# A change to a kernel

A Trainium2 kernel in raw Bass. Each change is traced through the code before it is run; then its result is given, and at the end why.

## The inputs

From the reference program:

~~~python
kernel_name = 'mk_decoder_postln_d1_seqx_r8_7f6edc'
~~~

The reference program's inputs, by name, type and shape:

~~~text
x: float32 [8, 256, 128]
ctx_1024: float32 [8, 512, 128]
L0_attn_W_DKV: float32 [128, 32]
L0_attn_W_UK: float32 [32, 128]
L0_attn_W_UV: float32 [32, 128]
L0_attn_W_UQ: float32 [128, 128]
L0_attn_W_O: float32 [128, 128]
L0_xattn_w_q: float32 [128, 128]
L0_xattn_w_k: float32 [128, 128]
L0_xattn_w_v: float32 [128, 128]
L0_xattn_w_o: float32 [128, 128]
L0_ffn_Wg: float32 [128, 8]
L0_ffn_W1: float32 [8, 128, 256]
L0_ffn_W2: float32 [8, 256, 128]
~~~

## The kernel

This version passes the check below.

~~~python
from contextlib import ExitStack
import concourse.bass as bass
from concourse import mybir
F32 = mybir.dt.float32
F32R = mybir.dt.float32r
BF16 = mybir.dt.bfloat16
ALU = mybir.AluOpType
ACT = mybir.ActivationFunctionType
AX = mybir.AxisListType
P = 128
B, T, D = 8, 256, 128
TC = 512
H, HD = 16, 8
E, HID = 8, 256
QT = T // P
NT = B * QT
SCALE = float(HD) ** -0.5
LN_EPS = 1e-5
TOPW_EPS = 1e-8
GATE = 17
MASKED = -1e30
KV = 512
VW = 32
ROW_M = 4 * HD
class Phase:
    def __init__(self, n, causal, keys, batches_per_step, ahead, item0, unit0, bank0, step0, batch0):
        self.n, self.causal, self.keys = n, causal, keys
        self.KC = keys // P
        self.bps = batches_per_step
        self.ahead = ahead
        self.G = 4 * batches_per_step
        self.S = B // batches_per_step
        self.UH = 2 if causal else 1
        self.UN = 4 // self.UH
        self.MB = 4 if causal else 8
        self.item0, self.unit0, self.bank0, self.step0, self.batch0 = item0, unit0, bank0, step0, batch0
        self.qcols = T * batches_per_step
        self.slots = 4
        self.at = {"K": (0, 3), "Q": (1, 1), "V": (4, 3)} if causal else {"K": (0, 1), "Q": (3, 1), "V": (2, 3)}
        self.q_lead = 1 if causal else 2
        self.load_at = [(2, 3), (3, 3), (5, 3), (7, 3)] if causal else [(1, 1), (2, 1), (3, 1), (3, 3)]
        self.x_before = {}
    def item(self, i, j):
        return i * self.G + (self.item0 + j)
    def units(self, i, j):
        return i * (self.G * self.UN) + (self.unit0 + j * self.UN)
    def banks(self, i, j):
        return i * (self.G * self.MB) + (self.bank0 + j * self.MB)
    def later(self, i, j, less, main, nxt):
        t = j + self.ahead - less
        if t < self.G:
            return (self, i, t) if main else None
        if nxt is self:
            return self, i, t
        if nxt is not None and j + nxt.ahead - less >= self.G:
            return nxt, 0, j + nxt.ahead - less - self.G
        return None
    def earlier(self, i, j, back, main, prev):
        if j >= back:
            return (self, i, j - back) if main else None
        if prev is self:
            return self, i, j - back
        return (prev, prev.S - 1, j - back + prev.G) if prev else None
    def events(self, i, j, hh, main, nxt, prev):
        ev = []
        if hh == 0:
            t = self.earlier(i, j, 2, main, prev)
            if t:
                ev.append(("U_T",) + t)
        if hh == 1:
            t = self.later(i, j, 1, main, nxt)
            if t:
                ev.append(("max_T",) + t)
        if nxt is self:
            for name in ("K", "Q", "V"):
                lead = self.q_lead if name == "Q" else 1
                if (j, hh) == self.at[name] and not (isinstance(i, int) and i + lead >= self.S):
                    ev.append((name, nxt, i, lead))
        elif nxt:
            for name in ("K", "Q", "V"):
                if (j, hh) == self.at[name]:
                    ev.append((name, nxt, 0, 0))
            if (j, hh) == (4, 1):
                ev.append(("Q", nxt, 0, 1))
        for after, slot, name in ((2, 3, "ctx_T"), (3, 2, "out_proj"), (4, 3, "x_T")):
            t = self.earlier(i, j, after, main, prev)
            if t and hh == slot and t[2] % 4 == 3:
                ev.append((name,) + t)
        return ev
    def count(self, i, main, nxt, prev):
        return sum(len(self.events(i, j, hh, main, nxt, prev)) for j in range(self.G) for hh in range(4))
    def x_start(self, i):
        if isinstance(i, int):
            return self.x_before[i]
        full = self.x_before[2] - self.x_before[1]
        return i * full + (self.x_before[1] - full)
    def slots_of_step(self, i, main, nxt, prev):
        x, n = self.x_start(i), 0
        for j in range(self.G):
            for hh in range(4):
                evs = []
                for ev in self.events(i, j, hh, main, nxt, prev):
                    evs.append(ev + (x + n,))
                    n += 1
                yield j, hh, evs
def run_steps(eng, first, second, step):
    step(first, -1, False, first, None)
    step(first, 0, True, first, None)
    with eng.Fori(1, first.S - 1) as i:
        step(first, i, True, first, first)
    step(first, first.S - 1, True, second, first)
    step(second, 0, True, second, first)
    with eng.Fori(1, second.S - 2) as i:
        step(second, i, True, second, second)
    step(second, second.S - 2, True, second, second)
    step(second, second.S - 1, True, None, second)
    step(second, second.S, False, None, second)
def count_events(first, second, x):
    for ph, other in ((first, None), (second, first)):
        for i in range(-1 if ph is first else 0, ph.S + (ph is second)):
            ph.x_before[i] = x
            nxt = ph if i < ph.S - 1 else second if ph is first else None
            x += ph.count(i, 0 <= i < ph.S, nxt, None if i < 0 else ph if i > 0 else other)
    return x
def run_blocks(eng, block):
    block(0)
    with eng.Fori(1, 4) as tb:
        block(tb)
def wait(eng, sem, value):
    if not isinstance(value, int) or value > 0:
        eng.wait_ge(sem, value)
def decoder_layer(nc, x_tok_d, kvT_d, wdkvT_d, wuk_d, wuv_d, self_wq_d, self_wo_d,
                  cross_wq_d, cross_wk_d, cross_wv_d, cross_wo_d, wg_d, w1_d, w2_d, out_d):
    SELF = Phase(0, True, T, 2, 3, 0, 0, 0, 0, 0)
    items, units, banks = B * 4, B * 4 * SELF.UN, B * 4 * SELF.MB
    CROSS = Phase(1, False, TC, 1, 2, items, units, banks, SELF.S, B)
    XN = count_events(SELF, CROSS, 1)
    ALL_UNITS, ALL_BANKS = units + B * 4 * CROSS.UN, banks + B * 4 * CROSS.MB
    ctx = ExitStack()
    with ctx:
        def sb(name, shape, dt=F32):
            return ctx.enter_context(nc.sbuf_tensor(name, shape, dt))
        def pb(name, shape):
            return ctx.enter_context(nc.psum_tensor(name, shape, F32))
        def sem(name):
            return ctx.enter_context(nc.semaphore(name))
        x_tok = sb("x_tok", [P, NT, D])
        xT = sb("xT", [P, B * T])
        kvT = sb("kvT", [P, KV])
        w_self = sb("w_self", [P, 4, D])
        w_cross = sb("w_cross", [P, 4, D])
        w_lat = sb("w_lat", [32, 3, D])
        w_gate = sb("w_gate", [P, E])
        w1 = sb("w1", [P, E, HID])
        w2 = sb("w2", [P, E, 2, D])
        ident = sb("ident", [P, P])
        ident_b = sb("ident_b", [P, P], BF16)
        mask_b = sb("mask_b", [P, P], BF16)
        k_parts = sb("k_parts", [P, 2, KV], F32R)
        q_parts = sb("q_parts", [P, 2, KV], F32R)
        k_stack = sb("k_stack", [P, 8192], F32R)
        q_stack = sb("q_stack", [P, 8192], F32R)
        probs = sb("probs", [P, 2, 4096])
        v_new = sb("v_new", [P, KV // P, D])
        v_aug = sb("v_aug", [P, KV // P, H, VW])
        mx = sb("mx", [P, 2, QT, 4])
        mx_row = sb("mx_row", [4, 2, T], F32R)
        u_sb = sb("u_sb", [P, T])
        rden = sb("rden", [P, QT, 4])
        ctxn = sb("ctxn", [P, QT, D])
        ctxT = sb("ctxT", [P, T])
        y_sb = sb("y_sb", [P, 4, D])
        xn = sb("xn", [P, QT, D])
        stats = sb("stats", [P, 4, 6])
        mv = sb("mv", [P, 4, 2])
        rstd = sb("rstd", [P, 4])
        minus_half = sb("minus_half", [P, 4])
        relu = sb("relu", [P, 2, 2, 512])
        act2 = sb("act2", [P, 2, 2, 512])
        lg_sb = sb("lg_sb", [E, 512])
        lmax = sb("lmax", [P, 4])
        lsub = sb("lsub", [P, 4, E])
        lexp = sb("lexp", [P, 4, E])
        lsum = sb("lsum", [P, 4])
        lrec = sb("lrec", [P, 4])
        gp = sb("gp", [P, 4, 2 * E])
        top = sb("top", [P, 4, E])
        rest = sb("rest", [P, 4, 2 * E])
        comb = sb("comb", [P, 4, E])
        acc = sb("acc", [P, 4, D])
        res = sb("res", [P, 4, D])
        ps_s = pb("ps_s", [P, 2, 1024])
        ps_m = pb("ps_m", [P, 2, 512])
        ps_u = pb("ps_u", [P, 512])
        ps_x = pb("ps_x", [P, 512])
        k_scr = [nc.dram_tensor("k_scr_s", (SELF.S, 4, P, KV), F32).ap(),
                 nc.dram_tensor("k_scr_c", (CROSS.S, 4, P, KV), F32).ap()]
        q_scr = [nc.dram_tensor("q_scr_s", (SELF.S, 4, P, SELF.qcols), F32).ap(),
                 nc.dram_tensor("q_scr_c", (CROSS.S, 4, P, CROSS.qcols), F32).ap()]
        kv_loaded = sem("kv_loaded")
        taken = sem("taken")
        x_loaded = sem("x_loaded")
        lat_loaded = sem("lat_loaded")
        w_loaded = sem("w_loaded")
        ffn_loaded = sem("ffn_loaded")
        init_done = sem("init_done")
        q_stack_zero = sem("q_stack_zero")
        const_done = sem("const_done")
        qk_done = sem("qk_done")
        exp_done = sem("exp_done")
        masked = sem("masked")
        max_done = sem("max_done")
        max_read = sem("max_read")
        q_row_zero = sem("q_row_zero")
        mx_loaded = [sem(f"mx_loaded{p}") for p in range(2)]
        pv_done = sem("pv_done")
        u_read = sem("u_read")
        x_full = sem("x_full")
        x_read = sem("x_read")
        k_hi, q_hi = sem("k_hi"), sem("q_hi")
        k_spilled, q_spilled = sem("k_spilled"), sem("q_spilled")
        stack_loaded = [[sem(f"stack{n}_{s}") for s in range(ph.slots)] for n, ph in enumerate((SELF, CROSS))]
        v_spread = sem("v_spread")
        rden_done = sem("rden_done")
        ln_chain = sem("ln_chain")
        mv_ready = sem("mv_ready")
        rstd_chain = sem("rstd_chain")
        x_new = sem("x_new")
        lg_done, lg_read, lt_done, lt_sub, lt_exp = (sem("lg_done"), sem("lg_read"), sem("lt_done"),
                                                     sem("lt_sub"), sem("lt_exp"))
        gate_chain = sem("gate_chain")
        h_done, relu_done, sq_done = sem("h_done"), sem("relu_done"), sem("sq_done")
        y_done, acc_chain = sem("y_done"), sem("acc_chain")
        fin_chain, fin_mv, fin_rstd = sem("fin_chain"), sem("fin_mv"), sem("fin_rstd")
        fin_done = sem("fin_done")
        stored = sem("stored")
        def apart(eng):
            eng.sem_inc(taken, 1)
        W = {SELF: w_self, CROSS: w_cross}
        def k_view(ph, slot_item, hh):
            n = (4 * slot_item + hh) * ph.keys
            return k_stack[:, n:n + ph.keys]
        def q_view(ph, slot_item, hh, q0=0, q1=T):
            n = (4 * slot_item + hh) * T
            return q_stack[:, n + q0:n + q1]
        block = ctx.enter_context(nc.Block())
        @block.sync
        def _(sp):
            sp.dma_start(w_lat[:, 0, :], wdkvT_d).then_inc(lat_loaded, 16)
            sp.dma_start(w_lat[:, 1, :], wuk_d).then_inc(lat_loaded, 16)
            sp.dma_start(w_lat[:, 2, :], wuv_d).then_inc(lat_loaded, 16)
            sp.dma_start(kvT[:, :], kvT_d[0]).then_inc(kv_loaded, 16)
            def step(ph, i, main, nxt, prev):
                for j, hh, evs in ph.slots_of_step(i, main, nxt, prev):
                    for name, eph, ei, arg, x in evs:
                        if name == "max_T":
                            sp.wait_ge(x_read, x + 1)
                            c = (arg % eph.G) * 4 * T
                            sp.dma_start(q_stack[ROW_M:ROW_M + 1, c:c + 4 * T].bitcast(F32),
                                         mx_row[:, arg % 2, :].bitcast(F32)).then_inc(mx_loaded[arg % 2], 16)
                        if name in ("K", "Q"):
                            sp.wait_ge(x_read, x + 1)
                            apart(sp)
                            scr = (k_scr if name == "K" else q_scr)[eph.n][ei + arg]
                            parts, cols = (k_parts, KV) if name == "K" else (q_parts, eph.qcols)
                            order = "(rep hl) p k -> rep p hl k" if name == "K" else "(hl rep) p k -> rep p hl k"
                            dst = scr.rearrange(order, rep=2)
                            for rep in range(2):
                                sp.dma_start(dst[rep], parts[:, :, 0:cols].bitcast(F32))\
                                  .then_inc(k_spilled if name == "K" else q_spilled, 16)
                        if name == "V" and not (eph is CROSS and isinstance(ei, int) and ei + arg == CROSS.S - 1):
                            sp.wait_ge(x_full, x + 1)
                            apart(sp)
                            sp.dma_start(kvT[:, :], kvT_d[ei + (arg + eph.step0 + 1)]).then_inc(kv_loaded, 16)
                    if nxt and (j, hh) in ph.load_at:
                        slot = ph.load_at.index((j, hh))
                        nph, ni = (ph, i + 1) if nxt is ph else (nxt, 0)
                        if main:
                            sp.wait_ge(qk_done, ph.units(i, (slot + 1) * (ph.G // ph.slots)))
                            apart(sp)
                        elif slot == 0:
                            sp.wait_ge(const_done, 1)
                            sp.wait_ge(q_stack_zero, 1)
                        if slot == 0:
                            sp.wait_ge(k_spilled, (i + (2 + ph.step0)) * 32)
                            sp.wait_ge(q_spilled, (i + (2 + ph.step0)) * 32)
                            apart(sp)
                        for scr, stack, width in ((k_scr, k_stack, nph.keys), (q_scr, q_stack, T)):
                            if nph is SELF:
                                bb, h0 = slot // 2, (slot % 2) * 8
                                cols = 8 * width
                                src = scr[0][ni].rearrange("r (d h) k -> (r d) h k", d=HD)\
                                    [:, h0:h0 + 8, bb * width:(bb + 1) * width]
                            else:
                                cols = 4 * width
                                src = scr[1][ni, :, 32 * slot:32 * slot + 32, :]\
                                    .rearrange("r (d h) k -> r d (h k)", d=HD)
                            sp.dma_start(stack[0:4 * HD, slot * cols:(slot + 1) * cols].bitcast(F32), src)\
                              .then_inc(stack_loaded[nph.n][slot], 16)
            run_steps(sp, SELF, CROSS, step)
            out_v = out_d.rearrange("(b t p) d -> b p t d", t=4, p=P)
            with sp.Fori(0, 4) as tb:
                sp.wait_ge(fin_done, tb * 4 + 4)
                apart(sp)
                sp.dma_start(out_v[tb], res[:, :, :]).then_inc(stored, 16)
            sp.wait_ge(stored, 16 * 4)
        @block.gpsimd
        def _(pool):
            pool.memset(ident[:, :], 0.0).then_inc(init_done, 1)
            pool.memset(ident_b[:, :], 0.0).then_inc(init_done, 1)
            pool.memset(mask_b[:, :], 0.0).then_inc(init_done, 1)
            pool.memset(k_stack[:, :].bitcast(F32), 0.0).then_inc(init_done, 1)
            pool.memset(v_aug[:, :, :, :].rearrange("p a b c -> p (a b c)"), 0.0).then_inc(init_done, 1)
            pool.wait_ge(init_done, 5)
            for m in (ident, ident_b):
                pool.affine_select(out=m[:, :], in_=m[:, :], compare_op=ALU.not_equal, fill=1.0, base=0,
                                   pattern=[[-1, P]], channel_multiplier=1).then_inc(init_done, 1)
            pool.affine_select(out=mask_b[:, :], in_=mask_b[:, :], compare_op=ALU.is_ge, fill=MASKED, base=0,
                               pattern=[[-1, P]], channel_multiplier=1).then_inc(init_done, 1)
            pool.memset(v_aug[:, :, :, HD:HD + 1].rearrange("p a b c -> p (a b c)"), 1.0).then_inc(init_done, 1)
            pool.memset(gp[:, :, E:2 * E], -1.0).then_inc(init_done, 1)
            pool.memset(minus_half[:, :], -0.5).then_inc(init_done, 1)
            pool.wait_ge(init_done, 11)
            pool.memset(k_stack[ROW_M:ROW_M + 1, :].bitcast(F32), -1.0).then_inc(init_done, 1)
            pool.wait_ge(init_done, 12)
            pool.memset(top[:, :, :], -1.0).then_inc(const_done, 1)
            def normalise(y, out, tiles, chain, base, done):
                apart(pool)
                pool.tensor_scalar(rstd[:, 0:tiles], mv[:, 0:tiles, 1], LN_EPS, 1.0, ALU.add, ALU.mult)\
                    .then_inc(chain, 1)
                pool.wait_ge(chain, base + 1)
                pool.tensor_tensor(rstd[:, 0:tiles], rstd[:, 0:tiles], minus_half[:, 0:tiles], ALU.pow)\
                    .then_inc(chain, 1)
                pool.wait_ge(chain, base + 2)
                apart(pool)
                for t in range(tiles):
                    pool.tensor_scalar(out[:, t, :], y[:, t, :], mv[:, t, 0:1], rstd[:, t:t + 1],
                                       ALU.subtract, ALU.mult).then_inc(done, 1)
            def step(ph, i, main, nxt, prev):
                for j in range(ph.G):
                    w = ph.item(i, j)
                    if j == 0 and main:
                        pool.wait_ge(x_read, ph.x_start(i))
                        wait(pool, pv_done, w)
                        apart(pool)
                        pool.tensor_scalar(v_aug[:, :, :, 0:HD],
                                           v_new[:, :, :].rearrange("p c (h d) -> p c h d", d=HD),
                                           1.0, 0.0, ALU.mult, ALU.add).then_inc(v_spread, 1)
                        pool.wait_ge(v_spread, i + (ph.step0 + 1))
                    if main and ph.causal:
                        pool.wait_ge(exp_done, ph.units(i, j + 1))
                        apart(pool)
                        pr = probs[:, j % 2, 0:2048].rearrange("p (b q) -> p b q", q=256)[:, :, 0:P]
                        pool.affine_select(out=pr, in_=pr, compare_op=ALU.is_ge, fill=0.0, base=0,
                                           pattern=[[0, 8], [1, P]], channel_multiplier=-1)\
                            .then_inc(masked, 1)
                    if main:
                        pool.wait_ge(qk_done, ph.units(i, j + 1))
                        apart(pool)
                        if ph.causal:
                            pool.wait_ge(masked, w + 1)
                            apart(pool)
                        c = j * 4 * T
                        pool.memset(q_stack[ROW_M:ROW_M + 1, c:c + 4 * T].bitcast(F32), 0.0).then_inc(q_row_zero, 1)
                        pool.wait_ge(q_row_zero, w + 1)
                    last = ph.earlier(i, j, 3, main, prev)
                    if last and last[2] % 4 == 3:
                        bph, bi, bj = last
                        bn = bi * bph.bps + (bph.batch0 + bj // 4)
                        pool.wait_ge(mv_ready, bn + 1)
                        normalise(y_sb, xn, QT, rstd_chain, bn * 2, x_new)
                        pool.wait_ge(x_new, bn * QT + QT)
            run_steps(pool, SELF, CROSS, step)
            def block_(tb):
                for e in range(E):
                    n = tb * (2 * E) + 2 * e
                    for c in range(2):
                        pool.wait_ge(relu_done, n + (c + 1))
                        wait(pool, y_done, tb * E + (e - 1))
                        pool.tensor_tensor(act2[:, e % 2, c, :], relu[:, e % 2, c, :], relu[:, e % 2, c, :],
                                           ALU.mult).then_inc(sq_done, 1)
                pool.wait_ge(fin_mv, tb * 4 + 4)
                wait(pool, stored, tb * 16)
                normalise(acc, res, 4, fin_rstd, tb * 2, fin_done)
            run_blocks(pool, block_)
        @block.scalar
        def _(act):
            def copy(out, in_):
                return nc.scalar.activation(out, in_, ACT.Copy)
            act.dma_start(w_self[:, 0, :], self_wq_d).then_inc(w_loaded, 16)
            act.dma_start(w_self[:, 3, :], self_wo_d).then_inc(w_loaded, 16)
            act.dma_start(x_tok[:, :, :], x_tok_d.rearrange("(t p) d -> p t d", p=P)).then_inc(x_loaded, 16)
            for n, d in enumerate((cross_wq_d, cross_wk_d, cross_wv_d, cross_wo_d)):
                act.dma_start(w_cross[:, n, :], d).then_inc(w_loaded, 16)
            act.dma_start(w_gate[:, :], wg_d).then_inc(ffn_loaded, 16)
            act.dma_start(w1[:, :, :], w1_d).then_inc(ffn_loaded, 16)
            act.dma_start(w2[:, :, :, :], w2_d).then_inc(ffn_loaded, 16)
            act.wait_ge(x_full, 1)
            copy(w_self[:, 1:3, :].rearrange("p a b -> p (a b)"), ps_x[:, 0:2 * D]).then_inc(x_read, 1)
            def step(ph, i, main, nxt, prev):
                for j, hh, evs in ph.slots_of_step(i, main, nxt, prev):
                    w = ph.item(i, j)
                    if hh == 0 and ph.earlier(i, j, 2, main, prev):
                        act.wait_ge(pv_done, w - 1)
                        copy(u_sb[:, :], ps_u[:, 0:T]).then_inc(u_read, 1)
                    if main and hh % ph.UH == 0:
                        u = hh // ph.UH
                        act.wait_ge(qk_done, ph.units(i, j) + (u + 1))
                        if hh == 0:
                            wait(act, pv_done, w - 1)
                        if ph.causal:
                            nc.scalar.activation(
                                probs[:, j % 2, u * 1024:u * 1024 + 1024]
                                .rearrange("p (h c) -> p h c", h=2)[:, :, 0:384],
                                ps_s[:, u % 2, :].rearrange("p (h c) -> p h c", h=2)[:, :, 0:384],
                                ACT.Exp, scale=SCALE).then_inc(exp_done, 1)
                        else:
                            nc.scalar.activation(probs[:, j % 2, hh * 1024:hh * 1024 + 1024], ps_s[:, u % 2, :],
                                                 ACT.Exp, scale=SCALE).then_inc(exp_done, 1)
                    for name, eph, ei, arg, x in evs:
                        if name in ("max_T", "K", "Q", "V", "ctx_T", "x_T"):
                            act.wait_ge(x_full, x + 1)
                        if name == "max_T":
                            copy(mx_row[:, arg % 2, :], ps_x[0:4, 0:T]).then_inc(x_read, 1)
                        if name == "K":
                            copy(k_parts[:, 0, :], ps_x[:, 0:KV]).then_inc(k_hi, 1)
                        if name == "Q":
                            wait(act, q_spilled, ei * 32 + 32 * (arg + eph.step0))
                            copy(q_parts[:, 0, 0:eph.qcols], ps_x[:, 0:eph.qcols]).then_inc(q_hi, 1)
                        if name == "V":
                            wait(act, v_spread, ei + (arg + eph.step0))
                            copy(v_new[:, :, :].rearrange("p c n -> p (c n)"), ps_x[:, 0:KV]).then_inc(x_read, 1)
                        if name == "ctx_T":
                            copy(ctxT[:, :], ps_x[:, 0:T]).then_inc(x_read, 1)
                        if name == "x_T":
                            b = ei * eph.bps + arg // 4
                            copy(x_tok[:, bass.ds(b * QT, QT), :], xn[:, :, :])
                            copy(xT[:, bass.ds(b * T, T)], ps_x[:, 0:T]).then_inc(x_read, 1)
            run_steps(act, SELF, CROSS, step)
            def block_(tb):
                act.wait_ge(lg_done, tb + 1)
                wait(act, lt_done, tb)
                copy(lg_sb[:, :], ps_x[0:E, 0:512]).then_inc(lg_read, 1)
                for e in range(E):
                    if e == 1:
                        act.wait_ge(lt_sub, tb + 1)
                        nc.scalar.activation(lexp[:, :, :], lsub[:, :, :], ACT.Exp).then_inc(lt_exp, 1)
                    for c in range(2):
                        n = tb * (2 * E) + (2 * e + c)
                        act.wait_ge(h_done, n + 1)
                        wait(act, sq_done, n - 3)
                        nc.scalar.activation(relu[:, e % 2, c, :], ps_s[:, e % 2, 512 * c:512 * c + 512],
                                             ACT.Relu).then_inc(relu_done, 1)
            run_blocks(act, block_)
        @block.vector
        def _(dve):
            v = nc.vector
            v.memset(q_stack[:, :].bitcast(F32), 0.0).then_inc(q_stack_zero, 1)
            dve.wait_ge(x_loaded, 16)
            def moments(y, tiles, chain, base, done):
                for t in range(tiles):
                    v.bn_stats(stats[:, t, :], y[:, t, :]).then_inc(chain, 1)
                dve.wait_ge(chain, base + tiles)
                apart(dve)
                for t in range(tiles):
                    done(t, v.bn_aggr(mv[:, t, :], stats[:, t, :]))
            def step(ph, i, main, nxt, prev):
                for j, hh, evs in ph.slots_of_step(i, main, nxt, prev):
                    t_item = ph.later(i, j, 0, main, nxt)
                    if t_item:
                        tph, ti, tj = t_item
                        if tph.causal:
                            dve.wait_ge(max_done, tph.banks(ti, tj) + (hh + 1))
                            v.tensor_reduce(out=mx[:, tj % 2, 0, hh:hh + 1], in_=ps_m[:, hh % 2, 0:P],
                                            axis=AX.X, op=ALU.max)
                            v.tensor_reduce(out=mx[:, tj % 2, 1, hh:hh + 1], in_=ps_m[:, hh % 2, P:3 * P],
                                            axis=AX.X, op=ALU.max).then_inc(max_read, 1)
                        else:
                            for t in range(QT):
                                dve.wait_ge(max_done, tph.banks(ti, tj) + (2 * hh + t + 1))
                                v.tensor_reduce(out=mx[:, tj % 2, t, hh:hh + 1], in_=ps_m[:, t, :],
                                                axis=AX.X, op=ALU.max).then_inc(max_read, 1)
                    for name, eph, ei, arg, x in evs:
                        if name in ("K", "Q"):
                            dve.wait_ge(k_hi if name == "K" else q_hi, ei + (arg + eph.step0 + 1))
                            parts, cols = (k_parts, KV) if name == "K" else (q_parts, eph.qcols)
                            v.tensor_tensor(parts[:, 1, 0:cols], ps_x[:, 0:cols],
                                            parts[:, 0, 0:cols].bitcast(F32), ALU.subtract).then_inc(x_read, 1)
                        if name == "U_T":
                            dve.wait_ge(x_full, x + 1)
                            g = arg % 4
                            u = ps_x[:, 0:T].rearrange("p (t h c) -> p t h c", t=QT, c=VW)
                            v.reciprocal(rden[:, :, :], u[:, :, :, HD]).then_inc(rden_done, 1)
                            dve.wait_ge(rden_done, eph.item(ei, arg) + 1)
                            o = ctxn[:, :, 32 * g:32 * g + 32].rearrange("p t (h c) -> p t h c", c=HD)
                            v.tensor_tensor(o, u[:, :, :, 0:HD],
                                            rden[:, :, :, None].broadcast_to([P, QT, 4, HD]),
                                            ALU.mult).then_inc(x_read, 1)
                        if name == "out_proj":
                            dve.wait_ge(x_full, x + 1)
                            b = ei * eph.bps + arg // 4
                            bn = ei * eph.bps + (eph.batch0 + arg // 4)
                            wait(dve, x_new, bn * QT)
                            v.tensor_tensor(y_sb[:, 0:QT, :],
                                            ps_x[:, 0:T].rearrange("p (t d) -> p t d", t=QT),
                                            x_tok[:, bass.ds(b * QT, QT), :], ALU.add).then_inc(x_read, 1)
                            dve.wait_ge(x_read, x + 1)
                            def done(t, ins):
                                if t == QT - 1:
                                    ins.then_inc(mv_ready, 1)
                            moments(y_sb, QT, ln_chain, bn * QT, done)
            run_steps(dve, SELF, CROSS, step)
            def block_(tb):
                g0 = tb * GATE
                def link(ins, n):
                    ins.then_inc(gate_chain, 1)
                    dve.wait_ge(gate_chain, g0 + n)
                    apart(dve)
                def acc_expert(e):
                    dve.wait_ge(y_done, tb * E + (e + 1))
                    for t in range(4):
                        src = x_tok[:, bass.ds(tb * 4 + t, 1), :].rearrange("p a d -> p (a d)") if e == 0 \
                            else acc[:, t, :]
                        v.scalar_tensor_tensor(acc[:, t, :], ps_m[:, e % 2, t * D:(t + 1) * D],
                                               comb[:, t, e:e + 1], src, op0=ALU.mult, op1=ALU.add)\
                            .then_inc(acc_chain, 1)
                dve.wait_ge(lt_done, tb + 1)
                lt = ps_u[:, 0:4 * E].rearrange("p (t e) -> p t e", t=4)
                link(v.tensor_reduce(out=lmax[:, :], in_=lt, axis=AX.X, op=ALU.max), 1)
                v.tensor_tensor(lsub[:, :, :], lt, lmax[:, :, None].broadcast_to([P, 4, E]),
                                ALU.subtract).then_inc(lt_sub, 1)
                dve.wait_ge(lt_exp, tb + 1)
                link(v.tensor_reduce(out=lsum[:, :], in_=lexp[:, :, :], axis=AX.X, op=ALU.add), 2)
                link(v.reciprocal(lrec[:, :], lsum[:, :]), 3)
                link(v.tensor_tensor(gp[:, :, 0:E], lexp[:, :, :], lrec[:, :, None].broadcast_to([P, 4, E]),
                                     ALU.mult), 4)
                for t in range(4):
                    v.max(out=rest[:, t, 0:E], in_=gp[:, t, 0:E]).then_inc(gate_chain, 1)
                dve.wait_ge(gate_chain, g0 + 8)
                link(v.tensor_copy(top[:, :, 0:2], rest[:, :, 0:2]), 9)
                link(v.scalar_tensor_tensor(lsum[:, :], top[:, :, 0], TOPW_EPS, top[:, :, 1],
                                            op0=ALU.add, op1=ALU.add), 10)
                link(v.reciprocal(lrec[:, :], lsum[:, :]), 11)
                for t in range(4):
                    v.match_replace(out=rest[:, t, :], in_to_replace=top[:, t, :], in_values=gp[:, t, :],
                                    imm_value=0.0).then_inc(gate_chain, 1)
                dve.wait_ge(gate_chain, g0 + 15)
                link(v.tensor_tensor(comb[:, :, :], gp[:, :, 0:E], rest[:, :, 0:E], ALU.subtract), 16)
                link(v.tensor_tensor(comb[:, :, :], comb[:, :, :], lrec[:, :, None].broadcast_to([P, 4, E]),
                                     ALU.mult), 17)
                for e in range(E):
                    if e > 0:
                        dve.wait_ge(acc_chain, tb * (4 * E) + 4 * e)
                    else:
                        wait(dve, fin_done, tb * 4)
                    acc_expert(e)
                dve.wait_ge(acc_chain, tb * (4 * E) + 4 * E)
                def done(t, ins):
                    ins.then_inc(fin_mv, 1)
                moments(acc, 4, fin_chain, tb * 4, done)
            run_blocks(dve, block_)
        @block.tensor
        def _(pe):
            mm = nc.tensor.matmul
            pe.wait_ge(lat_loaded, 48)
            for n in range(2):
                last = mm(ps_x[:, n * D:(n + 1) * D], w_lat[:, 0, :], w_lat[:, 1 + n, :], start=True, stop=True)
            last.then_inc(x_full, 1)
            pe.wait_ge(const_done, 1)
            def step(ph, i, main, nxt, prev):
                for j, hh, evs in ph.slots_of_step(i, main, nxt, prev):
                    w = ph.item(i, j)
                    if main and hh % ph.UH == 0:
                        u = hh // ph.UH
                        if hh == 0:
                            pe.wait_ge(mx_loaded[j % 2], i * (8 * ph.G) + 16 * ((ph.item0 + j) // 2 + 1))
                        wait(pe, exp_done, ph.units(i, j) + (u - 1))
                        for h in range(hh, hh + ph.UH):
                            for c in range(ph.KC):
                                q0 = c * P if ph.causal else 0
                                col = (h - hh) * 512 + c * T
                                last = mm(ps_s[:, u % 2, col:col + T - q0],
                                          k_view(ph, j, h)[:, c * P:(c + 1) * P], q_view(ph, j, h, q0, T),
                                          start=True, stop=True)
                        last.then_inc(qk_done, 1)
                    t_item = ph.later(i, j, 0, main, nxt)
                    if t_item:
                        tph, ti, tj = t_item
                        local = tj % tph.G
                        if hh == 0:
                            pe.wait_ge(stack_loaded[tph.n][local // (tph.G // tph.slots)],
                                       ti * 32 + 32 * (tj // tph.G + 1))
                            before = SELF.G if isinstance(ti, int) and ti + tj // tph.G == 0 else tph.G
                            wait(pe, q_row_zero, tph.item(ti, tj) + (1 - before))
                        kv = k_view(tph, local, hh)
                        if tph.causal:
                            wait(pe, max_read, tph.banks(ti, tj) + (hh - 1))
                            m = ps_m[:, hh % 2, 0:512].rearrange("p (b q) -> p b q", q=256)[:, :, 0:P]
                            mm(ps_m[:, hh % 2, 0:P], q_view(tph, local, hh, 0, P), kv[:, 0:P],
                               start=True, stop=False)
                            mm(ps_m[:, hh % 2, P:3 * P], q_view(tph, local, hh, P, T), kv, start=False, stop=False)
                            mm(m, ident_b[:, :], mask_b[:, None, :].broadcast_to([P, 2, P]),
                               start=False, stop=True).then_inc(max_done, 1)
                        else:
                            wait(pe, max_read, tph.banks(ti, tj) + (2 * hh - 1))
                            mm(ps_m[:, 0, :], q_view(tph, local, hh, 0, P), kv,
                               start=True, stop=True).then_inc(max_done, 1)
                    done = ph.earlier(i, j, 1, main, prev)
                    if done:
                        pph, pi, pj = done
                        first = 2 if pph.causal else 0
                        if hh == first:
                            if pph.causal:
                                pe.wait_ge(masked, w)
                            else:
                                pe.wait_ge(exp_done, pph.units(pi, pj + 1))
                            pe.wait_ge(v_spread, pi + (pph.step0 + pj // pph.G + 1))
                            wait(pe, u_read, w - 1)
                        c = hh - first
                        if c >= 0:
                            g, c0 = pj % 4, (pj % pph.G // 4) * pph.KC
                            for h in range(4):
                                q0 = c * P if pph.causal else 0
                                col = h * (512 if pph.causal else 1024) + c * T
                                last = mm(ps_u[32 * h:32 * h + 32, q0:T], v_aug[:, c0 + c, 4 * g + h, :],
                                          probs[:, pj % 2, col:col + T - q0],
                                          start=(c == 0), stop=(c == pph.KC - 1))
                            if hh == 3:
                                last.then_inc(pv_done, 1)
                    if t_item and not tph.causal:
                        wait(pe, max_read, tph.banks(ti, tj) + 2 * hh)
                        mm(ps_m[:, 1, :], q_view(tph, local, hh, P, T), kv,
                           start=True, stop=True).then_inc(max_done, 1)
                    for name, eph, ei, arg, x in evs:
                        wait(pe, x_read, x)
                        if name == "max_T":
                            pe.wait_ge(max_read, eph.banks(ei, arg + 1))
                            for t in range(QT):
                                last = nc.tensor.transpose(ps_x[0:4, t * P:(t + 1) * P], mx[:, arg % 2, t, :],
                                                           ident[:, :])
                        if name == "K":
                            pe.wait_ge(kv_loaded, ei * 16 + 16 * (arg + eph.step0 + 1))
                            last = mm(ps_x[:, 0:KV], W[eph][:, 1, :], kvT[:, :], start=True, stop=True)
                        if name == "Q":
                            if eph is SELF:
                                if isinstance(ei, int) and ei < 0:
                                    pe.wait_ge(w_loaded, 16 * 6)
                                src = kvT[:, :]
                            elif isinstance(ei, int):
                                src = xT[:, (ei + arg) * T:(ei + arg + 1) * T]
                            else:
                                src = xT[:, bass.ds((ei + arg) * T, T)]
                            last = mm(ps_x[:, 0:eph.qcols], W[eph][:, 0, :], src, start=True, stop=True)
                        if name == "V":
                            for c in range(KV // P):
                                last = mm(ps_x[:, c * D:(c + 1) * D], kvT[:, c * P:(c + 1) * P], W[eph][:, 2, :],
                                          start=True, stop=True)
                        if name == "U_T":
                            pe.wait_ge(u_read, eph.item(ei, arg) + 1)
                            for t in range(QT):
                                last = nc.tensor.transpose(ps_x[:, t * P:(t + 1) * P], u_sb[:, t * P:(t + 1) * P],
                                                           ident[:, :])
                        if name == "ctx_T":
                            for t in range(QT):
                                last = nc.tensor.transpose(ps_x[:, t * P:(t + 1) * P], ctxn[:, t, :], ident[:, :])
                        if name == "out_proj":
                            for t in range(QT):
                                last = mm(ps_x[:, t * D:(t + 1) * D], ctxT[:, t * P:(t + 1) * P], W[eph][:, 3, :],
                                          start=True, stop=True)
                        if name == "x_T":
                            pe.wait_ge(x_new, ei * (QT * eph.bps) + QT * (eph.batch0 + arg // 4 + 1))
                            for t in range(QT):
                                last = nc.tensor.transpose(ps_x[:, t * P:(t + 1) * P], xn[:, t, :], ident[:, :])
                        last.then_inc(x_full, 1)
            run_steps(pe, SELF, CROSS, step)
            pe.wait_ge(ffn_loaded, 48)
            pe.wait_ge(x_read, XN)
            pe.wait_ge(exp_done, ALL_UNITS)
            pe.wait_ge(max_read, ALL_BANKS)
            def block_(tb):
                toks = xT[:, bass.ds(tb * 512, 512)]
                def second(e):
                    wait(pe, acc_chain, tb * (4 * E) + 4 * (e - 1))
                    pe.wait_ge(sq_done, tb * (2 * E) + (2 * e + 2))
                    for t in range(4):
                        for c in range(2):
                            last = mm(ps_m[:, e % 2, t * D:(t + 1) * D], act2[:, e % 2, c, t * P:(t + 1) * P],
                                      w2[:, e, c, :], start=(c == 0), stop=(c == 1))
                    last.then_inc(y_done, 1)
                wait(pe, lg_read, tb)
                mm(ps_x[0:E, 0:512], w_gate[:, :], toks, start=True, stop=True).then_inc(lg_done, 1)
                for e in range(E):
                    for c in range(2):
                        wait(pe, relu_done, tb * (2 * E) + (2 * e + c - 3))
                        mm(ps_s[:, e % 2, 512 * c:512 * c + 512], w1[:, e, c * P:(c + 1) * P], toks,
                           start=True, stop=True).then_inc(h_done, 1)
                    if e == 0:
                        pe.wait_ge(lg_read, tb + 1)
                        wait(pe, lt_sub, tb)
                        apart(pe)
                        for t in range(4):
                            last = nc.tensor.transpose(ps_u[:, t * E:(t + 1) * E], lg_sb[:, t * P:(t + 1) * P],
                                                       ident[0:E, 0:E])
                        last.then_inc(lt_done, 1)
                    if e > 0:
                        second(e - 1)
                second(E - 1)
            run_blocks(pe, block_)
def kernel(x, ctx_1024, L0_attn_W_DKV, L0_attn_W_UK, L0_attn_W_UV, L0_attn_W_UQ, L0_attn_W_O,
           L0_xattn_w_q, L0_xattn_w_k, L0_xattn_w_v, L0_xattn_w_o, L0_ffn_Wg, L0_ffn_W1, L0_ffn_W2):
    import numpy as np
    import concourse.bacc as bacc
    from concourse.bass_utils import run_bass_kernel_spmd
    a = {n: np.asarray(v) for n, v in locals().items() if n[0] in "xcL"}
    x, ctx_kv = a["x"], a["ctx_1024"]
    by_dim = np.arange(D).reshape(H, HD).T.reshape(-1)
    by_group = np.arange(D).reshape(4, 4, HD).transpose(0, 2, 1).reshape(-1)
    kvT = np.concatenate([x.reshape(B // 2, KV, D).transpose(0, 2, 1), ctx_kv.transpose(0, 2, 1)])
    arrays = {
        "x_tok": x.reshape(B * T, D),
        "kvT": kvT,
        "wdkvT": a["L0_attn_W_DKV"].T,
        "wuk": a["L0_attn_W_UK"][:, by_dim],
        "wuv": a["L0_attn_W_UV"],
        "self_wq": a["L0_attn_W_UQ"][:, by_dim],
        "self_wo": a["L0_attn_W_O"],
        "cross_wq": a["L0_xattn_w_q"].T[:, by_group],
        "cross_wk": a["L0_xattn_w_k"].T[:, by_group],
        "cross_wv": a["L0_xattn_w_v"].T,
        "cross_wo": a["L0_xattn_w_o"].T,
        "wg": a["L0_ffn_Wg"],
        "w1": a["L0_ffn_W1"].transpose(1, 0, 2),
        "w2": a["L0_ffn_W2"].reshape(E, 2, P, D).transpose(2, 0, 1, 3),
    }
    arrays = {f"{n}_dram": np.ascontiguousarray(v) for n, v in arrays.items()}
    nc = bacc.Bacc("TRN2", target_bir_lowering=False, num_devices=1)
    args = [nc.dram_tensor(n, v.shape, mybir.dt.from_np(v.dtype), kind="ExternalInput").ap()
            for n, v in arrays.items()]
    out = nc.dram_tensor("out_dram", (B * T, D), F32, kind="ExternalOutput").ap()
    decoder_layer(nc, *args, out)
    r = run_bass_kernel_spmd(nc, [arrays], core_ids=[0])
    return r.results[0]["out_dram"].reshape(B, T, D)
~~~

## The check

Each version is built for the chip and then run in the instruction-level simulator with its race detector on. The run must end, and the outputs must be finite and agree with the reference within bounds. A version can fail by a data race, a semaphore race, a deadlock, NaN or inf, wrong values, a read of memory that it has not written, or a refusal by the build. The simulator fills memory that was never written with NaN and refuses most reads of bytes that still belong to an earlier tile.

## Change 1, to the kernel above

~~~diff
--- before.py
+++ after.py
@@ -36,9 +36,9 @@
         self.item0, self.unit0, self.bank0, self.step0, self.batch0 = item0, unit0, bank0, step0, batch0
         self.qcols = T * batches_per_step
         self.slots = 4
-        self.at = {"K": (0, 3), "Q": (1, 1), "V": (4, 3)} if causal else {"K": (0, 1), "Q": (3, 1), "V": (2, 3)}
-        self.q_lead = 1 if causal else 2
-        self.load_at = [(2, 3), (3, 3), (5, 3), (7, 3)] if causal else [(1, 1), (2, 1), (3, 1), (3, 3)]
+        self.at = {"K": (0, 3), "Q": (1, 2), "V": (4, 3)} if causal else {"V": (2, 3), "Q": (3, 2), "K": (3, 3)}
+        self.lead = {"K": 1, "Q": 1, "V": 1} if causal else {"V": 1, "Q": 2, "K": 2}
+        self.load_at = [(2, 3), (3, 3), (5, 3), (7, 3)] if causal else [(0, 3), (1, 3), (2, 3), (3, 3)]
         self.x_before = {}
     def item(self, i, j):
         return i * self.G + (self.item0 + j)
@@ -63,25 +63,21 @@
         return (prev, prev.S - 1, j - back + prev.G) if prev else None
     def events(self, i, j, hh, main, nxt, prev):
         ev = []
-        if hh == 0:
-            t = self.earlier(i, j, 2, main, prev)
-            if t:
-                ev.append(("U_T",) + t)
         if hh == 1:
             t = self.later(i, j, 1, main, nxt)
             if t:
                 ev.append(("max_T",) + t)
         if nxt is self:
-            for name in ("K", "Q", "V"):
-                lead = self.q_lead if name == "Q" else 1
+            for name, lead in self.lead.items():
                 if (j, hh) == self.at[name] and not (isinstance(i, int) and i + lead >= self.S):
                     ev.append((name, nxt, i, lead))
         elif nxt:
             for name in ("K", "Q", "V"):
                 if (j, hh) == self.at[name]:
                     ev.append((name, nxt, 0, 0))
-            if (j, hh) == (4, 1):
-                ev.append(("Q", nxt, 0, 1))
+            for name, at in (("Q", (5, 2)), ("K", (7, 2))):
+                if (j, hh) == at:
+                    ev.append((name, nxt, 0, 1))
         for after, slot, name in ((2, 3, "ctx_T"), (3, 2, "out_proj"), (4, 3, "x_T")):
             t = self.earlier(i, j, after, main, prev)
             if t and hh == slot and t[2] % 4 == 3:
@@ -215,6 +211,7 @@
         mx_loaded = [sem(f"mx_loaded{p}") for p in range(2)]
         pv_done = sem("pv_done")
         u_read = sem("u_read")
+        u_turned, u_divided = sem("u_turned"), sem("u_divided")
         x_full = sem("x_full")
         x_read = sem("x_read")
         k_hi, q_hi = sem("k_hi"), sem("q_hi")
@@ -400,9 +397,6 @@
             def step(ph, i, main, nxt, prev):
                 for j, hh, evs in ph.slots_of_step(i, main, nxt, prev):
                     w = ph.item(i, j)
-                    if hh == 0 and ph.earlier(i, j, 2, main, prev):
-                        act.wait_ge(pv_done, w - 1)
-                        copy(u_sb[:, :], ps_u[:, 0:T]).then_inc(u_read, 1)
                     if main and hh % ph.UH == 0:
                         u = hh // ph.UH
                         act.wait_ge(qk_done, ph.units(i, j) + (u + 1))
@@ -417,12 +411,17 @@
                         else:
                             nc.scalar.activation(probs[:, j % 2, hh * 1024:hh * 1024 + 1024], ps_s[:, u % 2, :],
                                                  ACT.Exp, scale=SCALE).then_inc(exp_done, 1)
+                    if hh == 3 and ph.earlier(i, j, 1, main, prev):
+                        act.wait_ge(pv_done, w)
+                        wait(act, u_turned, w - 1)
+                        copy(u_sb[:, :], ps_u[:, 0:T]).then_inc(u_read, 1)
                     for name, eph, ei, arg, x in evs:
                         if name in ("max_T", "K", "Q", "V", "ctx_T", "x_T"):
                             act.wait_ge(x_full, x + 1)
                         if name == "max_T":
                             copy(mx_row[:, arg % 2, :], ps_x[0:4, 0:T]).then_inc(x_read, 1)
                         if name == "K":
+                            wait(act, k_spilled, ei * 32 + 32 * (arg + eph.step0))
                             copy(k_parts[:, 0, :], ps_x[:, 0:KV]).then_inc(k_hi, 1)
                         if name == "Q":
                             wait(act, q_spilled, ei * 32 + 32 * (arg + eph.step0))
@@ -466,6 +465,7 @@
                     done(t, v.bn_aggr(mv[:, t, :], stats[:, t, :]))
             def step(ph, i, main, nxt, prev):
                 for j, hh, evs in ph.slots_of_step(i, main, nxt, prev):
+                    w = ph.item(i, j)
                     t_item = ph.later(i, j, 0, main, nxt)
                     if t_item:
                         tph, ti, tj = t_item
@@ -480,22 +480,23 @@
                                 dve.wait_ge(max_done, tph.banks(ti, tj) + (2 * hh + t + 1))
                                 v.tensor_reduce(out=mx[:, tj % 2, t, hh:hh + 1], in_=ps_m[:, t, :],
                                                 axis=AX.X, op=ALU.max).then_inc(max_read, 1)
+                    two_ago = ph.earlier(i, j, 2, main, prev)
+                    if hh == 0 and two_ago:
+                        dve.wait_ge(u_turned, w - 1)
+                        g = two_ago[2] % 4
+                        u = ps_u[:, T:2 * T].rearrange("p (t h c) -> p t h c", t=QT, c=VW)
+                        v.reciprocal(rden[:, :, :], u[:, :, :, HD]).then_inc(rden_done, 1)
+                        dve.wait_ge(rden_done, w - 1)
+                        o = ctxn[:, :, 32 * g:32 * g + 32].rearrange("p t (h c) -> p t h c", c=HD)
+                        v.tensor_tensor(o, u[:, :, :, 0:HD],
+                                        rden[:, :, :, None].broadcast_to([P, QT, 4, HD]),
+                                        ALU.mult).then_inc(u_divided, 1)
                     for name, eph, ei, arg, x in evs:
                         if name in ("K", "Q"):
                             dve.wait_ge(k_hi if name == "K" else q_hi, ei + (arg + eph.step0 + 1))
                             parts, cols = (k_parts, KV) if name == "K" else (q_parts, eph.qcols)
                             v.tensor_tensor(parts[:, 1, 0:cols], ps_x[:, 0:cols],
                                             parts[:, 0, 0:cols].bitcast(F32), ALU.subtract).then_inc(x_read, 1)
-                        if name == "U_T":
-                            dve.wait_ge(x_full, x + 1)
-                            g = arg % 4
-                            u = ps_x[:, 0:T].rearrange("p (t h c) -> p t h c", t=QT, c=VW)
-                            v.reciprocal(rden[:, :, :], u[:, :, :, HD]).then_inc(rden_done, 1)
-                            dve.wait_ge(rden_done, eph.item(ei, arg) + 1)
-                            o = ctxn[:, :, 32 * g:32 * g + 32].rearrange("p t (h c) -> p t h c", c=HD)
-                            v.tensor_tensor(o, u[:, :, :, 0:HD],
-                                            rden[:, :, :, None].broadcast_to([P, QT, 4, HD]),
-                                            ALU.mult).then_inc(x_read, 1)
                         if name == "out_proj":
                             dve.wait_ge(x_full, x + 1)
                             b = ei * eph.bps + arg // 4
@@ -605,6 +606,13 @@
                             wait(pe, max_read, tph.banks(ti, tj) + (2 * hh - 1))
                             mm(ps_m[:, 0, :], q_view(tph, local, hh, 0, P), kv,
                                start=True, stop=True).then_inc(max_done, 1)
+                    if hh == 0 and ph.earlier(i, j, 2, main, prev):
+                        pe.wait_ge(u_read, w - 1)
+                        wait(pe, u_divided, w - 2)
+                        for t in range(QT):
+                            last = nc.tensor.transpose(ps_u[:, T + t * P:T + (t + 1) * P],
+                                                       u_sb[:, t * P:(t + 1) * P], ident[:, :])
+                        last.then_inc(u_turned, 1)
                     done = ph.earlier(i, j, 1, main, prev)
                     if done:
                         pph, pi, pj = done
@@ -655,12 +663,8 @@
                             for c in range(KV // P):
                                 last = mm(ps_x[:, c * D:(c + 1) * D], kvT[:, c * P:(c + 1) * P], W[eph][:, 2, :],
                                           start=True, stop=True)
-                        if name == "U_T":
-                            pe.wait_ge(u_read, eph.item(ei, arg) + 1)
-                            for t in range(QT):
-                                last = nc.tensor.transpose(ps_x[:, t * P:(t + 1) * P], u_sb[:, t * P:(t + 1) * P],
-                                                           ident[:, :])
                         if name == "ctx_T":
+                            pe.wait_ge(u_divided, eph.item(ei, arg) + 1)
                             for t in range(QT):
                                 last = nc.tensor.transpose(ps_x[:, t * P:(t + 1) * P], ctxn[:, t, :], ident[:, :])
                         if name == "out_proj":
~~~

### Trace

1. Hunks in order.
- `Phase.__init__`: self Q moves to (1,2); cross V (2,3), Q (3,2), K (3,3); cross K lead becomes 2; cross `load_at` becomes (0,3),(1,3),(2,3),(3,3). Touches `kvT`, `k_scr`, `q_scr`, the stacks, `kv_loaded`, `k_spilled`.
- `events`: `U_T` removed from the `x_full`/`x_read` chain; in the last self step the lead-1 cross Q moves from (4,1) to (5,2) and K at (7,2) is added.
- New semaphores `u_turned`, `u_divided`.
- ScalarE: the `u_sb` copy of `ps_u[:, 0:T]` moves from hh 0 (two items back) to hh 3 (one item back); K copy gains a `k_spilled` wait.
- VectorE: reciprocal and multiply now read `ps_u[:, T:2*T]` at hh 0; old `U_T` block removed with its `x_full` wait and `x_read` increment.
- TensorE: transposes of `u_sb` write `ps_u[:, T:2*T]` at hh 0; `ctx_T` gains a `u_divided` wait.

2. Geometry of `ps_u`. `pb("ps_u", [P, 512])` is 512 fp32, 2048 bytes per partition. `ps_s` takes 4 banks, `ps_m` 2, `ps_u` 1, `ps_x` 1: all 8 banks, so `ps_u` is exactly one bank. Columns 0:256 (PV sums) and 256:512 (transposes) share it on all four quadrants. The transposes are fp32 into PSUM and VectorE reads one PSUM tensor per instruction, so the operands are legal.

3. Counts for the new semaphores, with w the global item. `pv_done` for item w-1 is posted at hh 3 of slot w, giving value w. ScalarE waits `pv_done >= w` and posts `u_read` = w. At slot w=2, hh 0, TensorE waits `u_read >= 1` (item 0 copied), skips `u_divided >= 0`, transposes and posts `u_turned` = 1. VectorE waits `u_turned >= 1`, `rden_done >= 1`, posts `u_divided` = 1. At w=5, hh 3, `ctx_T` for item 3 waits `u_divided >= 4`, posted at hh 0 of w=5. The last transpose is at w=65 (item 63), `u_read >= 64`, posted at w=64. The counts are met and no cycle appears here.

4. `u_sb` reuse. Can the copy of item w-1 overwrite `u_sb` during the transpose of item w-2? `wait(act, u_turned, w - 1)` closes it. Can a transpose overwrite columns 256:512 before the previous division? `wait(pe, u_divided, w - 2)` covers item w-3, the previous user.

5. VectorE read of columns 256:512 against TensorE's PV writes of columns 0:256. Are they ordered? The waits before the first PV matmul in slot w are:
`pe.wait_ge(masked, w)` or `pe.wait_ge(exp_done, ...)`, `pe.wait_ge(v_spread, ...)`, `wait(pe, u_read, w - 1)`.
None names `u_divided` or `rden_done`.

6. Self phase, w=2. PV starts at hh 2 (`first = 2`). VectorE order is reduce(hh 0), reciprocal, multiply, reduce(hh 1). TensorE at hh 2 waits `max_read >= banks + (hh - 1)` = banks+1, which is only the hh 0 reduce, issued before the reciprocal. The `max_T` event at hh 1 waits `max_read >= banks(item+1)`, reduces of the previous slot. At w=2 no `x_read` increment from VectorE falls between hh 0 and hh 2: `max_T` is read by ScalarE. `masked >= 2` comes from GpSimd after `exp_done`, with no link to VectorE's division. So the PV matmul for item 1, `mm(ps_u[32*h:32*h+32, q0:T], ...)`, is unordered with `v.reciprocal(rden, u[:, :, :, HD])` and the multiply for item 0. At hh 3 the wait is banks+2, the hh 1 reduce, which comes too late for the hh 2 matmuls.

7. Cross phase, for example w=40. `first = 0`, so the PV matmuls for item 39 are issued at hh 0 directly after `last.then_inc(u_turned, 1)`. That increment releases VectorE's read of the bank while TensorE proceeds to four matmuls of 256 columns into the same bank, heads 0 to 3 on quadrants 0 to 3, and again at hh 1. The overlap is the expected schedule in each cross item, not a corner case.

8. What the overlap means. The Trainium skill, "PSUM — Partial Sum Buffer", states that two engines on one bank and quadrant at once raise a collision even at different addresses, and that PSUM is to be guarded by bank, not address. The bytes are disjoint, the bank is not. The same page's warning on `first_mm`: the transposes clear the bank's written bits, but they come before the PV group's `start=(c == 0)` matmul and after the previous group ended, and matmuls complete in program order per the Trainium skill, "TensorE: Matmul & The Clock Gate". The sums are not damaged by that.

9. ScalarE copy against VectorE read of the same bank. The copy at hh 3 waits `pv_done >= w`, after TensorE's hh 3 wait on banks+2 (banks+5 for a cross `t_item`), a reduce issued after the multiply. That link is indirect; when `t_item` is absent in the last slots (w=62 to 64) it is missing, a second unordered pair.

10. K lead of 2 and `kvT`. `kvT_d` index 4+n is cross batch n. Last self step (ei=0, step0=4): K arg 0 at (0,3) waits `kv_loaded >= 80`, the fifth load, index 4. V arg 0 at (4,3) then loads index 5. K arg 1 at (7,2) waits 96, index 5: correct. Cross step i: V at (2,3) uses index 5+i for batch i+1, loads 6+i; K at (3,3) waits 16*(i+7), index 6+i, batch i+2. At i=5 this is 192, index 11, the twelfth load. V at i=6 skips the load by `ei + arg == CROSS.S - 1`; K is dropped for i=6,7. `Fori(1, 6)` covers 1 to 5. Consistent.

11. `k_spilled`. Self spills reach 128; cross arg 0 waits 128, arg 1 waits 160; cross i waits 32*(i+6), all earlier spills. The stack load at cross i waits (i+6)*32 = 192 at i=0, which includes batch 1. Its next spill comes at (3,3), after those waits on the same queue. `k_hi` waits ei+arg+step0+1 = 5, 6, then 7 at cross 0: matches.

12. Cross `load_at`. Slot s is reloaded at (s,3) after `qk_done >= units(i, s+1)`; the max pass of item s ran two slots earlier. The next step's item 0 is first read at j=2, waiting on the load issued at (0,3). Slot 3, issued at (3,3) after `x_read` for K, is read at j=1 of the next step; K needs only the load from (2,3). No cycle.

13. Weighing. Steps 3, 4 and 10 to 12 close. Step 6 finds an unordered TensorE write and VectorE read on the `ps_u` bank from w=2, on every schedule, and step 7 makes it simultaneous in the cross phase; step 9 is later and only possible. The forecast is a PSUM bank conflict reported as a data race; a pass needs the detector to compare bytes only.

Verdict before the run: it fails with a data race (chance of passing: 17 in 100).

### Result

The version failed with a data race.

~~~text
PsumBankConflict: PSUM bank conflict (core 0): PE WRITE(ps_u) and the earlier DVE READ(ps_u) both use PSUM bank 6, partitions 0-31, and nothing orders them: the earlier instruction is DVE instruction #48 and engine PE is only synchronized with DVE instructions through #47.
Prior Instruction I-2291 : DVE Reciprocal wait:S[u_turned]>=1 out=[dt.float32@rden_set:[[8, 128], [1, 8]]] in=[dt.float32@ps_u_set+264:[[512, 128], [32, 8]]]  update:S[rden_done]++1
Current Instruction I-3759 :  PE Matmult wait:S[u_read]>=1 out=[dt.float32@ps_u_set:[[512, 32], [1, 256]]] in=[dt.float32@probs_set+4096:[[8192, 128], [1, 256]], dt.float32@v_aug_set+128:[[2048, 128], [1, 32]]] start_tensor_calc=True stop_tensor_calc=False tile_size=(128, 32) tile_position=(0, 0) 
~~~

## Trying a fix

Step 6 found it, at w=2: DVE #48, the reciprocal after `u_turned` >= 1, against PE's first PV matmul in bank 6, PE synchronized only through #47. PV must wait for `u_divided`; cross reduces await a later matmul, so division must precede them. This also covers step 9.

~~~diff
--- before.py
+++ after.py
@@ -467,4 +467,15 @@
                 for j, hh, evs in ph.slots_of_step(i, main, nxt, prev):
                     w = ph.item(i, j)
+                    two_ago = ph.earlier(i, j, 2, main, prev)
+                    if hh == 0 and two_ago:
+                        dve.wait_ge(u_turned, w - 1)
+                        g = two_ago[2] % 4
+                        u = ps_u[:, T:2 * T].rearrange("p (t h c) -> p t h c", t=QT, c=VW)
+                        v.reciprocal(rden[:, :, :], u[:, :, :, HD]).then_inc(rden_done, 1)
+                        dve.wait_ge(rden_done, w - 1)
+                        o = ctxn[:, :, 32 * g:32 * g + 32].rearrange("p t (h c) -> p t h c", c=HD)
+                        v.tensor_tensor(o, u[:, :, :, 0:HD],
+                                        rden[:, :, :, None].broadcast_to([P, QT, 4, HD]),
+                                        ALU.mult).then_inc(u_divided, 1)
                     t_item = ph.later(i, j, 0, main, nxt)
                     if t_item:
@@ -481,15 +492,4 @@
                                 v.tensor_reduce(out=mx[:, tj % 2, t, hh:hh + 1], in_=ps_m[:, t, :],
                                                 axis=AX.X, op=ALU.max).then_inc(max_read, 1)
-                    two_ago = ph.earlier(i, j, 2, main, prev)
-                    if hh == 0 and two_ago:
-                        dve.wait_ge(u_turned, w - 1)
-                        g = two_ago[2] % 4
-                        u = ps_u[:, T:2 * T].rearrange("p (t h c) -> p t h c", t=QT, c=VW)
-                        v.reciprocal(rden[:, :, :], u[:, :, :, HD]).then_inc(rden_done, 1)
-                        dve.wait_ge(rden_done, w - 1)
-                        o = ctxn[:, :, 32 * g:32 * g + 32].rearrange("p t (h c) -> p t h c", c=HD)
-                        v.tensor_tensor(o, u[:, :, :, 0:HD],
-                                        rden[:, :, :, None].broadcast_to([P, QT, 4, HD]),
-                                        ALU.mult).then_inc(u_divided, 1)
                     for name, eph, ei, arg, x in evs:
                         if name in ("K", "Q"):
@@ -625,4 +625,5 @@
                             pe.wait_ge(v_spread, pi + (pph.step0 + pj // pph.G + 1))
                             wait(pe, u_read, w - 1)
+                            wait(pe, u_divided, w - 1)
                         c = hh - first
                         if c >= 0:
~~~

Division of item w-2 posts `u_divided` = w-1, and PV of item w-1 now waits for it; `pv_done` carries that order to the ScalarE copy. The new risk is a cycle: in the cross phase the second max matmul follows PV at hh 0. With division ahead of both reduces, VectorE needs only the transposes issued before PV. Counts also hold at w=64 and w=65. A hidden fault in the moved K and Q events remains possible, but passing is likelier. Chance of passing: 84 in 100.

The patched version passed the check.

The pass confirms that no bank conflict on `ps_u` and no deadlock remained in the simulator; the patched version was not run on a chip. The fault is cured. PV no longer overlaps the division: TensorE waits for the division before the first PV matmul of a slot, at hh 2 for a self item and at hh 0 for a cross item. `wait(pe, u_divided, w - 2)` is now redundant, since the preceding slot's PV waited for that count. The two edits were not tested apart.

## Why change 1 failed

The deciding rule comes from the Trainium skill, "PSUM — Partial Sum Buffer": two engines that access one bank and quadrant at once collide even at disjoint columns. On a chip an actual overlap raises `PSUM_COLLISION` and colliding readers mostly get wrong data, so the harm is real (not run).

In the original kernel the division read `ps_x`, under the `x_full`/`x_read` chain, and VectorE did not touch `ps_u` in attention.

The trace in hindsight. Steps 2, 5 and 6 decided it: one bank, no wait for the division of item w-2, and a `max_read` wait that falls short of the division. Step 5's list is incomplete: among others it leaves out `wait(pe, u_divided, w - 2)`, which stands before the transposes and so before PV in the same slot. That wait counts only the divisions through item w-3, so the gap that step 5 finds is real.

Step 7 is false for hh 0 in the cross slots that still have reduces. At hh 0 of w=40 in the failing version VectorE runs the reciprocal only after its second reduce, whose `max_done` wait is met by `mm(ps_m[:, 1, :], ...)`, and TensorE issues that matmul after the four PV matmuls. So `u_turned` alone does not release the read, and the hh 0 PV matmuls come before it. There the hh 1 PV matmuls are unordered with the division: the `max_read` wait before them reaches only the first hh 0 reduce. At w=62 to 64 no reduces are left, and there step 7 holds at hh 0 too. Step 13 leans on step 7 and is too strong in the same way.

That same order is why the wait alone would not do at hh 0: PV would wait for a division that stands behind a matmul issued after PV. The patched version therefore moves the division ahead of the reduces.

The doubt in step 13, "a pass needs the detector to compare bytes only", is settled: it compares bank and partitions.

The second pair of step 9, ScalarE's copy against VectorE's read, is closed in the patched version: the copy waits `pv_done >= w`, posted after the new `u_divided >= w - 1` wait. The cross overlap that remains of step 7, at hh 1 and in the last slots at hh 0, was not reached, since the check stopped earlier; the same wait closes it. The pass leaves the counts of steps 10 to 12 standing in the simulator.

To carry over. When a change packs a second buffer into free columns of a PSUM bank, list every engine that touches that bank and quadrant, and find a semaphore chain that orders each cross-engine pair. Disjoint columns do not separate them. Before adding a wait, check that what it waits for does not itself stand behind work issued after the wait.
